# A change to a kernel

A Trainium2 kernel in raw Bass. Each change is traced through the code before it is run; then its result is given, and at the end why.

## The inputs

From the reference program:

~~~python
kernel_name = 'mk_metaformer_d2_conv_nchw256_r4_a5b920'
~~~

The reference program's inputs, by name, type and shape:

~~~text
x: float32 [16, 64, 56, 56]
L0_conv_w_l: float32 [1, 16, 3, 3, 3]
L0_conv_b_l: float32 [1]
L0_conv_w_r: float32 [1, 16, 3, 3, 3]
L0_conv_b_r: float32 [1]
L0_ffn_Wg: float32 [64, 8]
L0_ffn_bg: float32 [8]
L0_ffn_W1: float32 [8, 64, 256]
L0_ffn_b1: float32 [8, 256]
L0_ffn_W2: float32 [8, 256, 64]
L0_ffn_b2: float32 [8, 64]
L1_conv_weights: float32 [36864, 1]
L1_conv_real_scaling_factor: float32 [1, 64, 1, 1]
L1_ffn_Wr: float32 [64, 8]
L1_ffn_br: float32 [8]
L1_ffn_W1: float32 [8, 64, 128]
L1_ffn_b1: float32 [8, 128]
L1_ffn_W2: float32 [8, 128, 64]
L1_ffn_b2: float32 [8, 64]
L1_ffn_gamma: float32 [64]
L1_ffn_beta: float32 [64]
~~~

## The kernel

This version passes the check below. Parts that the changes do not touch are left out, as marked.

~~~python
from contextlib import ExitStack
import concourse.bass as bass
from concourse import mybir
F32 = mybir.dt.float32
F32R = mybir.dt.float32r
BF16 = mybir.dt.bfloat16
I32 = mybir.dt.int32
ALU = mybir.AluOpType
ACT = mybir.ActivationFunctionType
AX = mybir.AxisListType
P = 128
T, C, HH, WW = 16, 64, 56, 56
PIX = HH * WW
NP = T // 2
ROWS = 8
KT = HH // ROWS
NT = NP * KT
TW = ROWS * WW
SUB = 4
GW = TW // SUB
HALF = 16
E = 8
# ... lines 23 to 29 left out
ST = 32
DT = NT - ST
CHUNK = 8
NCH = ST // CHUNK
CG = CHUNK * SUB * 2
NPR = E * (E - 1) // 2
BT = 256
NB = -(-((ST * TW * 2 + NPR * (BT - 1)) // BT) // 4) * 4
ROWW = C + 2
SUBW = 2 * ROWW + 2 * E
# ... lines 40 to 42 left out
ROUND = 12582912.0
EPS_C, EPS_T = 1e-6, 1e-5
def build(nc, A, out):
    top = ExitStack()
    semaphores = []
    def sem(ctx, name):
        s = ctx.enter_context(nc.semaphore(name))
        semaphores.append(s)
        return s
    def sbuf(ctx, name, shape, dt=F32):
        return ctx.enter_context(nc.sbuf_tensor(name, shape, dt))
    def psum(ctx, name, shape, dt=F32):
        return ctx.enter_context(nc.psum_tensor(name, shape, dt))
# ... lines 56 to 59 left out
    Z = dram("scr_gated", [NT + 2 * KT, 4 * HALF, TW])
    XN2 = dram("scr_xn2", [DT, P, TW])
    WT = dram("scr_wtok", [DT, 2 * E, TW])
    ROWS_OF = dram("scr_rows", [ST, GW, SUB * SUBW])
    XS = dram("scr_sorted", [NB * BT, ROWW])
    YS = dram("scr_sorted_out", [NB * BT, C])
    PID = dram("scr_pair_of_block", [GW, 2], I32)
# ... lines 67 to 69 left out
    X = sbuf(top, "X", [P, NT, TW])
# ... lines 71 to 80 left out
    def wait(engine, s, value):
        if not isinstance(value, int) or value > 0:
            engine.wait_ge(s, value)
# ... lines 84 to 94 left out
        def __init__(self, ctx, tag, nx, nv, depth=2, group=0, xc=None, split=None):
# ... lines 96 to 178 left out
    with top:
        moe0 = ExitStack()
# ... lines 181 to 293 left out
                def _(dve):
                    dve.memset(EPS[:, 0:1], EPS_C).then_inc(eps_set, 1)
                    dve.memset(EPS[:, 1:2], EPS_T).then_inc(eps_set, 1)
                    def step(n, m):
                        ln.dve_newton(dve, n, m, EPS_C)
                        wait(dve, xn_stored[m % 4], 8 * (n - m % 4))
                        wait(dve, part_ready, n - 3)
                        wait(dve, added, n - 3)
                        ln.dve_scale(dve, n, m, xn[:, m % 4])
                    every_tile(dve, step, UNIT, 0)
                @block.gpsimd
                def _(pool):
                    pool.memset(zero[:], 0.0).then_inc(zero_set, 1)
                    def step(n, m):
                        pool.wait_ge(ln.normed, n + 1)
                        x = tile(X, n)
                        pool.tensor_tensor(x, x, xn[:, m % 4], ALU.add).then_inc(added, 1)
                    every_tile(pool, step, UNIT, 0)
        with ExitStack() as ctx:
# ... lines 313 to 319 left out
            with nc.Block() as block:
# ... lines 321 to 336 left out
                def _(pool):
                    pool.memset(gt[:], 0.0).then_inc(zeroed, 1)
                @block.vector
                def _(dve):
                    for h in range(2):
                        for r in (0, HH + 1):
                            dve.memset(pb[h][:, r, :], 0.0).then_inc(zeroed, 1)
                    dve.wait_ge(z_in, 16 * NP)
                    for k in range(KT):
                        for f in range(4):
                            dve.wait_ge(spread, 4 * k + f + 1)
                            dve.tensor_tensor(z[:, f, k], bps[:, f, 0:TW], z[:, f, k], ALU.mult).then_inc(gated, 1)
# ... lines 349 to 371 left out
                def _(act):
                    act.wait_ge(zeroed, 5)
                    act.wait_ge(loaded, 16 * (4 + NP))
                    for k in range(KT):
                        act.wait_ge(summed, k + 1)
                        if k >= 2:
                            act.wait_ge(spread, 4 * (k - 1))
                        act.activation(gt[0:2 * T, k % 2], gps[:, k % 2, 0:TW], ACT.Tanh, bias=gb[:]).then_inc(tanhed, 1)
        gates.close()
        LG = sbuf(moe0, "logits", [GW, DT * SUB * 2, E])
        pos = sbuf(moe0, "position", [GW, ST * SUB * 2], I32)
        pw = sbuf(moe0, "pair_weights", [GW, ST * SUB * 2, 2])
        hs = sbuf(moe0, "hidden", [P, 2 * CH0, 2, TW])
        onehot = hs[0:GW].rearrange("p k a w -> p (k a w)").bitcast(BF16)\
            .rearrange("p (c j g) -> p c j g", c=NCH, j=NPR)
        rank = sbuf(moe0, "rank", [GW, NCH, CG])
# ... lines 388 to 396 stand in the diff
            xn = sbuf(ctx, "xn2", [P, 4, TW])
            raw = sbuf(ctx, "rows", [GW, 2, SUB, SUBW])
            lgs = sbuf(ctx, "sparse_logits", [GW, 2, CG, E])
            down_from = sbuf(ctx, "down_from", [GW, CG, E])
            key = sbuf(ctx, "rank_key", [GW, CG, E])
            rest = sbuf(ctx, "rank_rest", [GW, CG, E])
            top = sbuf(ctx, "rank_top", [GW, 2, CG])
            who = sbuf(ctx, "rank_who", [GW, 2, CG])
            hi = sbuf(ctx, "rank_hi", [GW, CG])
# ... lines 406 to 421 stand in the diff
                    def load(n, b):
# ... lines 423 to 438 stand in the diff
                            load(n, n // 4 % 2)
                        if ST <= n - 5 < NT:
                            sp.wait_ge(ln.normed, n - 4)
                            sp.dma_start(XN2[n - 5 - ST], xn[:, (n - 5) % 4]).then_inc(xn_stored[(n - 5) % 4], 16)
                        if 0 <= n - 6 < ST:
                            sp.wait_ge(raw_done, 2 * (n - 6) + 2)
                            sp.dma_start(ROWS_OF[n - 6], raw[:, n % 2].rearrange("p s w -> p (s w)"))\
                                .then_inc(raw_stored[n % 2], 16)
                    for b in range(4):
# ... lines 448 to 467 stand in the diff
                            wait(pe, raw_done, 2 * n + h - 1)
                            for s in range(2):
                                cols = slice(GW * (2 * h + s), GW * (2 * h + s) + GW)
                                if n < ST:
                                    mm = pe.matmul(rows_half(h)[:, s], xn[:, n % 4, cols], rg[:], start=True, stop=True)
                                else:
# ... lines 474 to 485 stand in the diff
                def _(act):
                    def copy_rows(n):
                        wait(act, lg_done, n - 1)
                        wait(act, raw_stored[n % 2], 16 * (min(n, ST) // 2))
                        for h in range(2):
                            act.wait_ge(rows_ready, 2 * n + h + 1)
                            if n < ST:
                                act.activation(raw[:, n % 2, 2 * h:2 * h + 2], rows_half(h), ACT.Copy).then_inc(raw_done, 1)
                            else:
                                act.activation(raw[:, n % 2, 2 * h:2 * h + 2, 2 * ROWW:], rows_half(h)[:, :, 2 * ROWW:],
                                               ACT.Copy).then_inc(raw_done, 1)
                    for n in range(NT + 5):
                        if 0 <= n - 1 < NT:
                            ln.act_square(act, n - 1, n - 1)
                        if 0 <= n - 2 < NT:
# ... lines 501 to 515 stand in the diff
                            k = n % CHUNK * SUB * 2
                            to = lgs[:, n // CHUNK % 2, k:k + SUB * 2, :]
                        else:
                            to = LG[:, (n - ST) * SUB * 2:(n - ST + 1) * SUB * 2, :]
                        dve.tensor_tensor(to.rearrange("p (s i) e -> p s (i e)", i=2), raw[:, n % 2, :, 2 * ROWW:],
                                          bg[:].rearrange("p (s i) e -> p s (i e)", i=2), ALU.add).then_inc(lg_done, 1)
                    def norm(n):
                        ln.dve_newton(dve, n, n, EPS_T)
                        wait(dve, rows_ready, 2 * (n - 3))
# ... lines 525 to 527 left out
                    def rank_step(c, s):
                        L = lgs[:, c % 2]
# ... lines 530 to 555 left out
                        elif s == 13:
                            ins = dve.tensor_tensor(lo[:], who[:, 0], who[:, 1], ALU.min)
                        elif s == 14:
                            ins = dve.scalar_tensor_tensor(out=code[:], in0=hi[:], scalar=float(E), in1=lo[:],
                                                           op0=ALU.mult, op1=ALU.add)
                        elif s == 15:
                            ins = dve.tensor_tensor(onehot[:, c], code[:].unsqueeze(1).broadcast_to(table),
                                                    code_of[:].unsqueeze(2).broadcast_to(table), ALU.is_equal)
                        elif s == 16:
                            o = onehot[:, c].rearrange("p j g -> p (j g)")
                            ins = dve.tensor_tensor_scan(seen[:].rearrange("p j g -> p (j g)"), o, o, 0.0, ALU.add, ALU.max)
                        elif s == 17:
                            ins = dve.tensor_copy(ends[:, c], seen[:, :, CG - 1])
                        elif s == 18:
                            ins = dve.tensor_tensor(seen[:], seen[:], onehot[:, c], ALU.mult)
# ... lines 571 to 581 stand in the diff
                            keep_logits(n - 6)
                        c, k = divmod(n - CHUNK - 6, CHUNK)
                        if 0 <= c < NCH:
# ... lines 585 to 590 stand in the diff
        w2 = sbuf(moe0, "w2", [P, E, CH0, C])
        b1 = sbuf(moe0, "b1", [P, E, CH0])
        b2 = sbuf(moe0, "b2", [P, E])
        S = sbuf(moe0, "tokens", [P, 2, TW])
        WB = sbuf(moe0, "w_bc", [P, 2, E, TW])
        countdown = sbuf(moe0, "countdown", [GW, G, E])
# ... lines 597 to 604 left out
        ident = sbuf(moe0, "ident", [P, P])
        wst = sbuf(moe0, "w_stage", [GW, 2, SUB, 32])
        wtt = sbuf(moe0, "w_strips", [P, 2, GW])
        wps = psum(moe0, "w_psum", [P, 2, 512])
        consts, prepared, top2_done, tanh_done, transposed, copied = (
            sem(moe0, "p4_" + s) for s in ("consts", "prepared", "top2", "tanh", "transposed", "copied"))
        tok_in = [sem(moe0, f"p4_tok{b}") for b in range(2)]
        wb_in = [sem(moe0, f"p4_wb{b}") for b in range(2)]
        wt_stored = [sem(moe0, f"p4_wt_stored{b}") for b in range(2)]
        SN = E * CH0
        NU = DT // 2
        TOP2_STEPS = 17
        GAP_STEP = 11
# ... lines 618 to 620 left out
        def load_tokens(sp, n, b):
            sp.dma_start(S[:, b], XN2[bass.ds(n, 1)].rearrange("o p w -> (o p) w")).then_inc(tok_in[b], 16)
        def load_weights(sp, n, b):
            for a in range(2):
                sp.dma_start(WB[C * a:C * a + C, b], WT[bass.ds(n, 1), E * a:E * a + E]
                             .rearrange("o e w -> (o e) w").partition_broadcast(C)).then_inc(wb_in[b], 16)
        def store_weights(sp, u):
            for b in range(2):
                sp.wait_ge(copied, 2 * u + b + 1)
                for s in range(SUB):
                    sp.dma_start(WT[bass.ds(2 * u + b, 1), :, GW * s:GW * (s + 1)]
                                 .rearrange("o r w -> (o r) w"), wtt[32 * s:32 * s + 2 * E, b])\
                        .then_inc(wt_stored[b], 16)
        def transpose_weights(pe, u):
            pe.wait_ge(top2_done, TOP2_STEPS * (u + 1))
            wait(pe, copied, 2 * u)
            for b in range(2):
                pe.transpose(weights_psum(b), wst[:, b].rearrange("p s r -> p (s r)"), ident[0:GW, 0:GW])\
                    .then_inc(transposed, 1)
        def tanh(act, u):
            act.wait_ge(top2_done, TOP2_STEPS * u + GAP_STEP + 1)
            act.activation(th[:], gap[:], ACT.Tanh, scale=0.5).then_inc(tanh_done, 1)
        def copy_weights(act, u):
            for b in range(2):
                act.wait_ge(transposed, 2 * u + 2)
                wait(act, wt_stored[b], 16 * SUB * u)
                act.activation(wtt[:, b], weights_psum(b), ACT.Copy).then_inc(copied, 1)
# ... lines 648 to 651 left out
        def top2_step(dve, u, s):
            L = LG[:, bass.ds(u * G, G), :]
# ... lines 654 to 668 left out
            elif s == 5:
                ins = dve.scalar_tensor_tensor(out=rest[:], in0=chosen[:, 0], scalar=-3.0e38, in1=L,
                                               op0=ALU.mult, op1=ALU.add)
            elif s == GAP_STEP:
                ins = dve.tensor_tensor(gap[:], best[:, 0], best[:, 1], ALU.subtract)
            elif s in (12, 13):
                if s == 12:
                    dve.wait_ge(tanh_done, u + 1)
                ins = dve.tensor_scalar(w12[:, s - 12], th[:], 0.5 if s == 12 else -0.5, 0.5, ALU.mult, ALU.add)
            elif s in (14, 15):
                ins = dve.tensor_tensor(chosen[:, s - 14], chosen[:, s - 14],
                                        w12[:, s - 14].unsqueeze(2).broadcast_to(over), ALU.mult)
            else:
                wait(dve, transposed, 2 * u)
# ... lines 683 to 795 stand in the diff
            xs = sbuf(ctx, "block_tokens", [P, 2, BT])
            ys = sbuf(ctx, "block_out", [P, 2, BT])
            share = sbuf(ctx, "block_shares", [P, 4, 2, 2])
# ... lines 799 to 814 stand in the diff
            got = [sem(ctx, f"p4s_got{b}") for b in range(4)]
            D1 = NU // 2
            ONE = SUB * SUBW
# ... lines 818 to 843 left out
            def turned_at(u, k, late):
                g, r = divmod(16 * (u - D1) + k - 3 - late, 3)
                return g if r == 0 and 0 <= g < ST - 1 else None
# ... lines 847 to 874 stand in the diff
                                       yo[:, n % 2].rearrange("p s c -> p (s c)")).then_inc(y_out[n % 2], 16)
                    for b in range(2):
                        pool.wait_ge(y_out[b], 16 * NB // 2)
                    for k in range(ST):
                        wait(pool, turned, k - 3)
                        for g in range(SUB * 2):
                            i = SUB * 2 * k + g
                            pool.indirect_dma_start(gathered(k)[:, C * g:C * g + C], None, YS,
                                                    bass.IndirectOffsetOnAxis(pos[:, i:i + 1], 0)).then_inc(got[k % 4], 16)
                @block.sync
                def _(sp):
# ... lines 886 to 900 left out
                    def step(n, m):
# ... lines 902 to 905 left out
                            sp.wait_ge(turn, n + 2)
                            load_rows(n + 5, (m + 1) % 4)
# ... lines 908 to 914 stand in the diff
                            refill(u, b)
                    store_weights(sp, D1)
                    refill(D1 - 1, 0)
                    sp.wait_ge(pid_in, 16)
                    sp.wait_ge(sent, 16 * ST * SUB * 2)
# ... lines 920 to 933 left out
                def _(pe):
# ... lines 935 to 1008 left out
                    def step(n, m):
# ... lines 1010 to 1016 left out
                        for c in range(CH0):
                            if in_blocks(n):
# ... lines 1019 to 1025 stand in the diff
                    pe.wait_ge(weighted, E * 2 * D1)
                    tokens_wait(0, 0)
                    turn_tokens(0, 0)
# ... lines 1029 to 1039 left out
                def _(act):
# ... lines 1041 to 1062 left out
                    def step(n, m):
                        if in_blocks(n - 1):
                            block_out(n - 1, (m - 1) % 4)
# ... lines 1066 to 1071 stand in the diff
                    every_block(act, step)
                    for u in range(D1, NU):
                        body(u, u + 2 < NU, u + 1 < NU)
                @block.vector
                def _(dve):
                    def add_back(g):
                        dve.wait_ge(turned, g + 1)
# ... lines 1079 to 1106 left out
                    def weigh_rows(n, m):
                        dve.wait_ge(back, n + 1)
                        wait(dve, y_out[m % 2], 8 * (n - m % 2))
                        for s in range(2):
                            dve.tensor_scalar(part[:, m % 2, s], back_psum(s)[:, C:2 * C],
                                              share[:, m % 4, s, 1:2], None, ALU.mult).then_inc(part_done, 1)
                        for s in range(2):
                            dve.wait_ge(part_done, 2 * n + s + 1)
                            dve.scalar_tensor_tensor(out=yo[:, m % 2, s], in0=back_psum(s)[:, 0:C],
                                                     scalar=share[:, m % 4, s, 0:1], in1=part[:, m % 2, s],
                                                     op0=ALU.mult, op1=ALU.add).then_inc(yo_done, 1)
                    def step(n, m):
                        if in_blocks(n + 2):
# ... lines 1120 to 1125 stand in the diff
                    every_block(dve, step)
                    for u in range(D1, NU):
                        body(u, u + 2 < NU)
                    add_back(ST - 1)
        moe0.close()
        with ExitStack() as ctx:
# ... lines 1132 to 1139 left out
            cps = psum(ctx, "conv_psum", [P, 2, 512])
# ... lines 1141 to 1310 left out
                    def link(ins, mark=None):
                        steps[0] += 1
                        ins.then_inc(s_v, 1)
                        dve.wait_ge(s_v, steps[0])
                        marks[mark] = steps[0]
# ... lines 1316 to 1319 left out
                        link(dve.tensor_tensor(t3["shift"][:], src[:], bc(mx[:]), ALU.subtract), mark)
# ... lines 1321 to 1329 left out
                    link(dve.tensor_copy(t3["rank"][:], t3["iota"][:]))
# ... lines 1331 to 1362 left out
                def _(act):
                    for n, mark in enumerate(("exp1", "exp2")):
                        act.wait_ge(s_v, marks[mark])
                        act.activation(t3["ex"][:], t3["shift"][:], ACT.Exp).then_inc(s_a, 1)
                    act.wait_ge(s_v, marks["exp3"])
                    act.activation(ee[:], dd[:], ACT.Exp).then_inc(s_a, 1)
# ... lines 1369 to 1381 left out
                def _(pool):
                    pool.sem_clear(first_stages)
                @block.sync
                def _(sp):
                    sp.dma_start(wr[0:C, :], A["w_route"]).then_inc(consts, 16)
                    sp.dma_start(wr[C:P, :], A["w_route"]).then_inc(consts, 16)
                    sp.dma_start(br[:].rearrange("p a e -> p (a e)"), A["b_route"].partition_broadcast(NP))\
                        .then_inc(consts, 16)
                    sp.wait_ge(s_v, marks["out"])
                    sp.dma_start(IDX, pidi[:].rearrange("p a s -> p (a s)")).then_inc(s_out, 16)
                    sp.dma_start(WSEL, wsel[:].rearrange("p a s -> p (a s)")).then_inc(s_out, 16)
                    sp.wait_ge(s_out, 32)
# ... lines 1394 to 1455 left out
                    def load_tokens(p, b, k):
                        sp.dma_start(u[:, b, k], XN4[bass.ds(KT * p + k, 1)].rearrange("o p w -> (o p) w"))\
                            .then_inc(tok_in[b][k], 16)
# ... lines 1459 to 1571 left out
                def _(pool):
                    def second(p, k):
                        pool.wait_ge(q_done, KT * p + k + 1)
                        pool.tensor_tensor(sq[:, k], sq[:, k], r[:, k], ALU.mult).then_inc(q2_done, 1)
                    def pair(p, b, last):
                        for k in range(KT):
                            second(p, k)
                    every_pair(pool, pair)
# ... lines 1580 to 1639 left out
def kernel(**inputs):
# ... lines 1641 to 1645 left out
    def zeros(*shape):
        return np.zeros(shape, f)
# ... lines 1648 to 1650 left out
        for im in range(2):
# ... lines 1652 to 1671 left out
    for im in range(2):
        w_gate[im, :, im] = v["L0_ffn_Wg"]
        conv_w[im, :, :, im] = v["L1_conv_weights"].reshape(C, C, 9).transpose(1, 2, 0)
    rows_gate = zeros(P, SUBW)
    for im in range(2):
# ... lines 1677 to 1682 stand in the diff
    a["before"] = np.triu(np.ones((GW, GW), f), 1)
    first, second = v["L0_ffn_W1"], v["L0_ffn_W2"].reshape(E, CH0, P, C).transpose(0, 2, 1, 3)
    pair_w = zeros(NPR, P, PWC)
# ... lines 1686 to 1693 left out
    w1 = v["L0_ffn_W1"].transpose(1, 0, 2).reshape(C, E * H0)
# ... lines 1695 to 1707 left out
    block = np.kron(np.eye(2), np.ones((C, C))) / C
# ... lines 1709 to 1717 left out
~~~

## The check

Each version is built for the chip and then run in the instruction-level simulator with its race detector on. The run must end, and the outputs must be finite and agree with the reference within bounds. A version can fail by a data race, a semaphore race, a deadlock, NaN or inf, wrong values, a read of memory that it has not written, or a refusal by the build. The simulator fills memory that was never written with NaN and refuses most reads of bytes that still belong to an earlier tile.

## Change 1, to the kernel above

~~~diff
--- before.py
+++ after.py
@@ -388,9 +388,31 @@
         ends = sbuf(moe0, "scan_ends", [GW, NCH, NPR])
         gaps = sbuf(moe0, "pair_gap", [GW, NCH * CG])
         lower = sbuf(moe0, "first_is_lower", [GW, NCH * CG])
+        move = sbuf(moe0, "moved_rows", [GW, 2, 2, SUB * SUBW])
+        sent, fixed = sem(moe0, "p4s_sent"), sem(moe0, "p4s_fixed")
+        rows_in = [sem(moe0, f"p4s_rows{b}") for b in range(2)]
+        NJ = ST // 2
+        EARLY = 2
+        def fetch(pool, j):
+            wait(pool, sent, 16 * 2 * SUB * 2 * (j - 1))
+            pool.dma_start(move[:, j % 2], ROWS_OF[2 * j:2 * j + 2].rearrange("t p w -> p t w"))\
+                .then_inc(rows_in[j % 2], 16)
+        def send(pool, j):
+            pool.wait_ge(rows_in[j % 2], 16 * (j // 2 + 1))
+            rows_ = move[:, j % 2].rearrange("p t (s w) -> p (t s) w", w=SUBW)
+            for im in range(2):
+                at = ROWW * im + C
+                pool.tensor_copy(rows_[:, :, at:at + 2],
+                                 pw[:, 16 * j:16 * j + 16, :].rearrange("p (q i) v -> p q i v", i=2)[:, :, im])\
+                    .then_inc(fixed, 1)
+            pool.wait_ge(fixed, 2 * j + 2)
+            for g in range(16):
+                sub, im = divmod(g, 2)
+                pool.indirect_dma_start(XS, bass.IndirectOffsetOnAxis(pos[:, 16 * j + g:16 * j + g + 1], 0),
+                                        rows_[:, sub, ROWW * im:ROWW * im + ROWW], None).then_inc(sent, 16)
         with ExitStack() as ctx:
-            zs = sbuf(ctx, "shifted", [P, 2, 4, TW])
-            zo = sbuf(ctx, "own", [P, 2, 4, TW])
+            win = sbuf(ctx, "shifted_and_own", [P, 2, 4, TW])
+            sel = sbuf(ctx, "shift_sel", [P, P])
             rg = sbuf(ctx, "rows_gate", [P, SUBW])
             bg = sbuf(ctx, "b_gate", [GW, SUB * 2, E])
             code_of = sbuf(ctx, "pair_code", [GW, NPR])
@@ -406,16 +428,39 @@
             lo = sbuf(ctx, "rank_lo", [GW, CG])
             code = sbuf(ctx, "rank_code", [GW, CG])
             seen = sbuf(ctx, "rank_seen", [GW, NPR, CG])
+            lane = sbuf(ctx, "lane", [GW, 2])
+            before = sbuf(ctx, "before", [GW, GW])
+            ones = sbuf(ctx, "ones_gw", [GW, GW])
+            row = sbuf(ctx, "row_counts", [GW, NCH, NPR])
+            nb = sbuf(ctx, "pair_blocks", [GW, 3, NPR])
+            end_b = sbuf(ctx, "pair_end", [GW, NPR])
+            beg_b = sbuf(ctx, "pair_begin", [GW, NPR])
+            base = sbuf(ctx, "pair_base", [GW, NCH, NPR])
+            found = sbuf(ctx, "base_found", [GW, CG])
+            signed = sbuf(ctx, "half_tanh", [GW, NCH * CG])
+            thp = sbuf(ctx, "pair_tanh", [GW, NCH * CG])
+            past = sbuf(ctx, "pairs_past", [GW, NPR])
+            pidf = sbuf(ctx, "pair_of_block", [GW, 2])
+            pidi = sbuf(ctx, "pair_of_block_i", [GW, 2], I32)
             rps = psum(ctx, "rows_psum", [P, 2, 512])
-            ln = Norm(ctx, "ln2", 4, 2)
-            consts, zeroed, moved, added, rows_ready, raw_done, lg_done, rank_done = (
-                sem(ctx, "p3_" + s) for s in ("consts", "zeroed", "moved", "added", "rows_ready", "raw", "lg_done", "rank"))
+            dps = psum(ctx, "shift_psum", [P, 512])
+            ln = Norm(ctx, "ln2", 3, 2)
+            consts, prepared, shifted, added, rows_ready, raw_done, lg_done, rank_done = (
+                sem(ctx, "p3_" + s) for s in ("consts", "prepared", "shifted", "added", "rows_ready", "raw", "lg_done", "rank"))
+            place_done, counted, thp_done, pid_out = (sem(ctx, "p3_" + s) for s in ("place", "counted", "tanh", "pid"))
             z_in = [sem(ctx, f"p3_z{b}") for b in range(2)]
             xn_stored = [sem(ctx, f"p3_xn_stored{b}") for b in range(4)]
             raw_stored = [sem(ctx, f"p3_raw_stored{b}") for b in range(2)]
             RANK_STEPS = 20
+            RANKED = CHUNK * (NCH + 1) + 5
+            COUNT_STEPS, WEIGHT_STEPS, BASE_STEPS, PID_STEPS = 2, 3, 9, 5
+            BASED = COUNT_STEPS + WEIGHT_STEPS + BASE_STEPS
+            PLACED = BASED + 3 * NCH
+            PLACE_STEPS = PLACED + PID_STEPS
             def rows_half(h):
                 return rps[0:GW, h, 0:2 * SUBW].rearrange("p (s w) -> p s w", w=SUBW)
+            before_of = dps[0:GW, 0:NCH * NPR].rearrange("p (c j) -> p c j", j=NPR)
+            total_of = dps[0:GW, NCH * NPR:NCH * NPR + NPR]
             with nc.Block() as block:
                 @block.sync
                 def _(sp):
@@ -423,16 +468,18 @@
                         def gated(tile_of, a, c0, c1):
                             return Z[tile_of:tile_of + 4, 2 * HALF * a + c0:2 * HALF * a + c1].rearrange("k c w -> c k w")
                         left, right = (0, HALF), (HALF, 2 * HALF)
-                        for a in range(2):
-                            sp.dma_start(zo[C * a:C * a + 2 * HALF, b], gated(n + KT, a, 0, 2 * HALF)).then_inc(z_in[b], 16)
-                        sp.dma_start(zs[0:HALF, b], gated(n + KT, 1, *left)).then_inc(z_in[b], 16)
-                        sp.dma_start(zs[HALF:2 * HALF, b], gated(n, 1, *right)).then_inc(z_in[b], 16)
-                        sp.dma_start(zs[C:C + HALF, b], gated(n + 2 * KT, 0, *left)).then_inc(z_in[b], 16)
-                        sp.dma_start(zs[C + HALF:C + 2 * HALF, b], gated(n + KT, 0, *right)).then_inc(z_in[b], 16)
+                        sp.dma_start(win[C:P, b], Z[n + KT:n + KT + 4].rearrange("k c w -> c k w")).then_inc(z_in[b], 16)
+                        sp.dma_start(win[0:HALF, b], gated(n + KT, 1, *left)).then_inc(z_in[b], 16)
+                        sp.dma_start(win[HALF:2 * HALF, b], gated(n, 1, *right)).then_inc(z_in[b], 16)
+                        sp.dma_start(win[2 * HALF:3 * HALF, b], gated(n + 2 * KT, 0, *left)).then_inc(z_in[b], 16)
+                        sp.dma_start(win[3 * HALF:C, b], gated(n + KT, 0, *right)).then_inc(z_in[b], 16)
+                    sp.dma_start(sel[:], A["shift_sel"]).then_inc(consts, 16)
                     sp.dma_start(rg[:], A["rows_gate"]).then_inc(consts, 16)
                     sp.dma_start(bg[:].rearrange("p s e -> p (s e)"), A["b_gate"].partition_broadcast(GW))\
                         .then_inc(consts, 16)
                     sp.dma_start(code_of[:], A["pair_code"].partition_broadcast(GW)).then_inc(consts, 16)
+                    sp.dma_start(before[:], A["before"]).then_inc(consts, 16)
+                    sp.dma_start(lane[:], A["lane"]).then_inc(consts, 16)
                     for n in range(NT + 6):
                         if n % 4 == 0 and n < NT:
                             wait(sp, added, n - 4)
@@ -448,20 +495,38 @@
                         sp.wait_ge(xn_stored[b], 16 * DT // 4)
                     for b in range(2):
                         sp.wait_ge(raw_stored[b], 16 * ST // 2)
+                    sp.wait_ge(place_done, PLACE_STEPS)
+                    sp.dma_start(PID, pidi[:]).then_inc(pid_out, 16)
+                    sp.wait_ge(pid_out, 16)
                 @block.gpsimd
                 def _(pool):
-                    for b in range(2):
-                        for a in range(2):
-                            pool.memset(zs[C * a + 2 * HALF:C * (a + 1), b], 0.0).then_inc(zeroed, 1)
-                    pool.wait_ge(zeroed, 8 + E)
-                    for n in range(NT):
-                        if n % 4 == 0:
-                            pool.wait_ge(z_in[n // 4 % 2], 96 * (n // 8 + 1))
-                        d = zs[:, n // 4 % 2, n % 4]
-                        pool.tensor_tensor(d, d, zo[:, n // 4 % 2, n % 4], ALU.subtract).then_inc(moved, 1)
+                    def stored_rows(j):
+                        for b in range(2):
+                            pool.wait_ge(raw_stored[b], 16 * (j + 1))
+                    stored_rows(0)
+                    fetch(pool, 0)
+                    for j in range(EARLY):
+                        stored_rows(j + 1)
+                        fetch(pool, j + 1)
+                        pool.wait_ge(place_done, BASED + 3 * (2 * j // CHUNK) + 3)
+                        send(pool, j)
                 @block.tensor
                 def _(pe):
-                    pe.wait_ge(consts, 48)
+                    pe.wait_ge(consts, 96)
+                    def shift(n):
+                        if n % 4 == 0:
+                            pe.wait_ge(z_in[n // 4 % 2], 80 * (n // 8 + 1))
+                        pe.matmul(dps[:, 0:TW], sel[:], win[:, n // 4 % 2, n % 4], start=True, stop=True).then_inc(shifted, 1)
+                    def count_rows():
+                        pe.wait_ge(place_done, COUNT_STEPS)
+                        for c in range(NCH):
+                            mm = pe.matmul(before_of[:, c], before[:], row[:, c], start=True, stop=(c == 0))
+                            for d in range(c):
+                                mm = pe.matmul(before_of[:, c], ones[:], row[:, d], start=False, stop=(d == c - 1))
+                        for c in range(NCH):
+                            mm = pe.matmul(total_of, ones[:], row[:, c], start=(c == 0), stop=(c == NCH - 1))
+                        mm.then_inc(counted, 1)
+                        pe.wait_ge(place_done, BASED)
                     def rows_of(n):
                         pe.wait_ge(ln.normed, n + 1)
                         for h in range(2):
@@ -474,12 +539,17 @@
                                     mm = pe.matmul(rows_half(h)[:, s, 2 * ROWW:], xn[:, n % 4, cols], rg[:, 2 * ROWW:],
                                                    start=True, stop=True)
                             mm.then_inc(rows_ready, 1)
+                    shift(0)
                     for n in range(NT + 4):
                         if 0 <= n - 2 < NT:
                             ln.pe_var(pe, n - 2, n - 2)
                         if n < NT:
                             pe.wait_ge(added, n + 1)
                             ln.pe_centre(pe, n, n, tile(X, n))
+                        if n == RANKED + 2:
+                            count_rows()
+                        if n + 1 < NT:
+                            shift(n + 1)
                         if 0 <= n - 4 < NT:
                             rows_of(n - 4)
                 @block.scalar
@@ -501,15 +571,16 @@
                             ln.act_seed(act, n - 2, n - 2, 1)
                         if 0 <= n - 5 < NT:
                             copy_rows(n - 5)
+                        if n == RANKED:
+                            act.wait_ge(rank_done, RANK_STEPS * NCH)
+                            act.activation(thp[:], gaps[:], ACT.Tanh, scale=0.5).then_inc(thp_done, 1)
                 @block.vector
                 def _(dve):
-                    for b in range(2):
-                        for a in range(2):
-                            dve.memset(zo[C * a + 2 * HALF:C * (a + 1), b], 0.0).then_inc(zeroed, 1)
                     for e in range(E):
-                        dve.memset(down_from[:, :, e], float(E - e)).then_inc(zeroed, 1)
-                    dve.wait_ge(zeroed, 8 + E)
-                    dve.wait_ge(consts, 48)
+                        dve.memset(down_from[:, :, e], float(E - e)).then_inc(prepared, 1)
+                    dve.memset(ones[:], 1.0).then_inc(prepared, 1)
+                    dve.wait_ge(prepared, E + 1)
+                    dve.wait_ge(consts, 96)
                     def keep_logits(n):
                         dve.wait_ge(raw_done, 2 * n + 2)
                         if n < ST:
@@ -571,11 +642,73 @@
                         else:
                             ins = dve.tensor_reduce(rank[:, c], seen[:].rearrange("p j g -> p g j"), AX.X, ALU.add)
                         ins.then_inc(rank_done, 1)
+                    def place_step(s):
+                        if s == 0:
+                            dve.wait_ge(rank_done, RANK_STEPS * NCH)
+                        wait(dve, place_done, s)
+                        b = s - COUNT_STEPS - WEIGHT_STEPS
+                        c, t = divmod(s - BASED, 3)
+                        k, v = divmod(s - PLACED, 2)
+                        if s == 0:
+                            ins = dve.tensor_copy(row[:, :, 0], ends[:, :, 0])
+                        elif s == 1:
+                            ins = dve.tensor_tensor(row[:, :, 1:], ends[:, :, 1:], ends[:, :, :NPR - 1], ALU.subtract)
+                        elif s == 2:
+                            dve.wait_ge(thp_done, 1)
+                            ins = dve.scalar_tensor_tensor(out=signed[:], in0=lower[:], scalar=-0.5, in1=thp[:],
+                                                           op0=ALU.add, op1=ALU.mult)
+                        elif s == 3:
+                            ins = dve.tensor_scalar(pw[:, :, 0], signed[:], 0.5, None, ALU.add)
+                        elif s == 4:
+                            ins = dve.tensor_scalar(pw[:, :, 1], signed[:], -1.0, 0.5, ALU.mult, ALU.add)
+                        elif b == 0:
+                            dve.wait_ge(counted, 1)
+                            ins = dve.tensor_scalar(nb[:, 0], total_of, 1.0 / BT, 0.5 - 0.5 / BT, ALU.mult, ALU.add)
+                        elif b == 1:
+                            ins = dve.tensor_scalar(nb[:, 1], nb[:, 0], ROUND, None, ALU.add)
+                        elif b == 2:
+                            ins = dve.tensor_scalar(nb[:, 2], nb[:, 1], -ROUND, None, ALU.add)
+                        elif b == 3:
+                            ins = dve.tensor_tensor_scan(end_b[:], nb[:, 2], nb[:, 2], 0.0, ALU.add, ALU.max)
+                        elif b == 4:
+                            ins = dve.tensor_tensor(beg_b[:], end_b[:], nb[:, 2], ALU.subtract)
+                        elif b == 5:
+                            ins = dve.tensor_scalar(beg_b[:], beg_b[:], float(BT), -1.0, ALU.mult, ALU.add)
+                        elif b == 6:
+                            ins = dve.tensor_copy(base[:, :, 0], before_of[:, :, 0])
+                        elif b == 7:
+                            ins = dve.tensor_tensor(base[:, :, 1:], before_of[:, :, 1:], ends[:, :, :NPR - 1], ALU.subtract)
+                        elif b == 8:
+                            ins = dve.tensor_tensor(base[:], base[:], beg_b[:].unsqueeze(1).broadcast_to([GW, NCH, NPR]),
+                                                    ALU.add)
+                        elif s < PLACED and t == 0:
+                            ins = dve.tensor_tensor(seen[:], onehot[:, c],
+                                                    base[:, c].unsqueeze(2).broadcast_to([GW, NPR, CG]), ALU.mult)
+                        elif s < PLACED and t == 1:
+                            ins = dve.tensor_reduce(found[:], seen[:].rearrange("p j g -> p g j"), AX.X, ALU.add)
+                        elif s < PLACED:
+                            ins = dve.tensor_tensor(pos[:, CG * c:CG * c + CG], found[:], rank[:, c], ALU.add)
+                        elif k < 2 and v == 0:
+                            ins = dve.tensor_scalar(past[:], end_b[:], lane[:, k:k + 1], None, ALU.is_le)
+                        elif k < 2:
+                            ins = dve.tensor_reduce(pidf[:, k:k + 1], past[:], AX.X, ALU.add)
+                        else:
+                            ins = dve.tensor_scalar(pidi[:], pidf[:], float(NPR - 1), None, ALU.min)
+                        ins.then_inc(place_done, 1)
+                    def placed_at(n):
+                        if n == RANKED + 1:
+                            return range(0, COUNT_STEPS + WEIGHT_STEPS)
+                        if n == RANKED + 2:
+                            return range(COUNT_STEPS + WEIGHT_STEPS, BASED + 3)
+                        if RANKED + 3 <= n < RANKED + 2 + NCH:
+                            c = n - RANKED - 2
+                            return range(BASED + 3 * c, BASED + 3 * c + 3)
+                        return range(PLACED, PLACE_STEPS) if n == RANKED + 2 + NCH else range(0)
                     for n in range(NT + 6):
                         if n < NT:
                             x = tile(X, n)
-                            dve.wait_ge(moved, n + 1)
-                            dve.tensor_tensor(x, x, zs[:, n // 4 % 2, n % 4], ALU.add).then_inc(added, 1)
+                            dve.wait_ge(shifted, n + 1)
+                            dve.tensor_tensor(x, x, dps[:, 0:TW], ALU.add).then_inc(added, 1)
                         if 0 <= n - 3 < NT:
                             norm(n - 3)
                         if 0 <= n - 6 < NT:
@@ -585,6 +718,8 @@
                             for s in range(RANK_STEPS):
                                 if s * CHUNK // RANK_STEPS == k:
                                     rank_step(c, s)
+                        for s in placed_at(n):
+                            place_step(s)
         first_stages = range(semaphores[1].num, semaphores[-1].num + 1)
         G = 2 * SUB * 2
         w1 = sbuf(moe0, "w1", [P, E * H0])
@@ -683,113 +818,6 @@
                 ins = dve.tensor_tensor(stage_of_experts(), by_tile(chosen[:, 0]), by_tile(chosen[:, 1]), ALU.add)
             ins.then_inc(top2_done, 1)
         with ExitStack() as ctx:
-            lane = sbuf(ctx, "lane", [GW, 2])
-            before = sbuf(ctx, "before", [GW, GW])
-            ones = sbuf(ctx, "ones_gw", [GW, GW])
-            row = sbuf(ctx, "row_counts", [GW, NCH, NPR])
-            nb = sbuf(ctx, "pair_blocks", [GW, 3, NPR])
-            end_b = sbuf(ctx, "pair_end", [GW, NPR])
-            beg_b = sbuf(ctx, "pair_begin", [GW, NPR])
-            base = sbuf(ctx, "pair_base", [GW, NCH, NPR])
-            look = sbuf(ctx, "base_lookup", [GW, 2, NPR, CG])
-            found = sbuf(ctx, "base_found", [GW, 2, CG])
-            signed = sbuf(ctx, "half_tanh", [GW, NCH * CG])
-            thp = sbuf(ctx, "pair_tanh", [GW, NCH * CG])
-            past = sbuf(ctx, "pairs_past", [GW, 2, NPR])
-            pidf = sbuf(ctx, "pair_of_block", [GW, 2])
-            pidi = sbuf(ctx, "pair_of_block_i", [GW, 2], I32)
-            cps = psum(ctx, "counts_psum", [P, 2, 512])
-            rank_in, v_done, counted, thp_done, pid_out = (
-                sem(ctx, "p3b_" + s) for s in ("in", "v", "counted", "tanh", "pid"))
-            marks = {}
-            with nc.Block() as block:
-                @block.vector
-                def _(dve):
-                    steps = [0]
-                    def link(ins, mark=None):
-                        steps[0] += 1
-                        ins.then_inc(v_done, 1)
-                        dve.wait_ge(v_done, steps[0])
-                        marks[mark] = steps[0]
-                    for e in range(E):
-                        dve.memset(countdown[:, :, e], float(E - e)).then_inc(prepared, 1)
-                    dve.memset(wst[:], 0.0).then_inc(prepared, 1)
-                    dve.wait_ge(prepared, E + 1)
-                    link(dve.memset(ones[:], 1.0))
-                    link(dve.tensor_copy(row[:, :, 0], ends[:, :, 0]))
-                    link(dve.tensor_tensor(row[:, :, 1:], ends[:, :, 1:], ends[:, :, :NPR - 1], ALU.subtract), "rows")
-                    for s in range(GAP_STEP + 1):
-                        top2_step(dve, 0, s)
-                    before_of = cps[0:GW, 0, 0:NCH * NPR].rearrange("p (c j) -> p c j", j=NPR)
-                    dve.wait_ge(rank_in, 32)
-                    dve.wait_ge(counted, 2)
-                    link(dve.tensor_scalar(nb[:, 0], cps[0:GW, 1, 0:NPR], 1.0 / BT, 0.5 - 0.5 / BT, ALU.mult, ALU.add))
-                    link(dve.tensor_scalar(nb[:, 1], nb[:, 0], ROUND, None, ALU.add))
-                    link(dve.tensor_scalar(nb[:, 2], nb[:, 1], -ROUND, None, ALU.add))
-                    link(dve.tensor_tensor_scan(end_b[:], nb[:, 2], nb[:, 2], 0.0, ALU.add, ALU.max), "ends")
-                    link(dve.tensor_tensor(beg_b[:], end_b[:], nb[:, 2], ALU.subtract))
-                    link(dve.tensor_scalar(beg_b[:], beg_b[:], float(BT), -1.0, ALU.mult, ALU.add))
-                    link(dve.tensor_copy(base[:, :, 0], before_of[:, :, 0]))
-                    link(dve.tensor_tensor(base[:, :, 1:], before_of[:, :, 1:], ends[:, :, :NPR - 1], ALU.subtract))
-                    link(dve.tensor_tensor(base[:], base[:], beg_b[:].unsqueeze(1).broadcast_to([GW, NCH, NPR]), ALU.add))
-                    for s in range(GAP_STEP + 1, TOP2_STEPS):
-                        top2_step(dve, 0, s)
-                    for c in range(NCH):
-                        link(dve.tensor_tensor(look[:, c % 2], onehot[:, c],
-                                               base[:, c].unsqueeze(2).broadcast_to([GW, NPR, CG]), ALU.mult))
-                        link(dve.tensor_reduce(found[:, c % 2], look[:, c % 2].rearrange("p j g -> p g j"), AX.X, ALU.add))
-                        link(dve.tensor_tensor(pos[:, CG * c:CG * c + CG], found[:, c % 2], rank[:, c], ALU.add))
-                    for k in range(2):
-                        link(dve.tensor_scalar(past[:, k], end_b[:], lane[:, k:k + 1], None, ALU.is_le))
-                        link(dve.tensor_reduce(pidf[:, k:k + 1], past[:, k], AX.X, ALU.add))
-                    link(dve.tensor_scalar(pidi[:], pidf[:], float(NPR - 1), None, ALU.min), "pid")
-                    dve.wait_ge(thp_done, 1)
-                    link(dve.scalar_tensor_tensor(out=signed[:], in0=lower[:], scalar=-0.5, in1=thp[:],
-                                                  op0=ALU.add, op1=ALU.mult))
-                    link(dve.tensor_scalar(pw[:, :, 0], signed[:], 0.5, None, ALU.add))
-                    link(dve.tensor_scalar(pw[:, :, 1], signed[:], -1.0, 0.5, ALU.mult, ALU.add))
-                    for s in range(TOP2_STEPS):
-                        top2_step(dve, 1, s)
-                @block.tensor
-                def _(pe):
-                    pe.wait_ge(rank_in, 32)
-                    pe.wait_ge(v_done, marks["rows"])
-                    o = cps[0:GW, 0, 0:NCH * NPR].rearrange("p (c j) -> p c j", j=NPR)
-                    for c in range(NCH):
-                        mm = pe.matmul(o[:, c], before[:], row[:, c], start=True, stop=(c == 0))
-                        for d in range(c):
-                            mm = pe.matmul(o[:, c], ones[:], row[:, d], start=False, stop=(d == c - 1))
-                    mm.then_inc(counted, 1)
-                    for c in range(NCH):
-                        mm = pe.matmul(cps[0:GW, 1, 0:NPR], ones[:], row[:, c], start=(c == 0), stop=(c == NCH - 1))
-                    mm.then_inc(counted, 1)
-                    pe.wait_ge(consts, 80)
-                    transpose_weights(pe, 0)
-                @block.scalar
-                def _(act):
-                    tanh(act, 0)
-                    act.activation(thp[:], gaps[:], ACT.Tanh, scale=0.5).then_inc(thp_done, 1)
-                    copy_weights(act, 0)
-                    tanh(act, 1)
-                @block.sync
-                def _(sp):
-                    sp.dma_start(before[:], A["before"]).then_inc(rank_in, 16)
-                    sp.dma_start(lane[:], A["lane"]).then_inc(rank_in, 16)
-                    sp.dma_start(ident[:], A["ident"]).then_inc(consts, 16)
-                    for b in range(2):
-                        load_tokens(sp, b, b)
-                    sp.dma_start(w1[:], A["w1"]).then_inc(consts, 16)
-                    sp.dma_start(b1[:], A["b1"]).then_inc(consts, 16)
-                    sp.dma_start(w2[:], A["w2"]).then_inc(consts, 16)
-                    sp.dma_start(b2[:], A["b2"]).then_inc(consts, 16)
-                    store_weights(sp, 0)
-                    for b in range(2):
-                        sp.wait_ge(wt_stored[b], 16 * SUB)
-                        load_weights(sp, b, b)
-                    sp.wait_ge(v_done, marks["pid"])
-                    sp.dma_start(PID, pidi[:]).then_inc(pid_out, 16)
-                    sp.wait_ge(pid_out, 16)
-        with ExitStack() as ctx:
             pr = sbuf(ctx, "weighted", [P, 2, TW])
             wpb = sbuf(ctx, "block_weights", [P, 4, PWC])
             tkb = sbuf(ctx, "block_rows", [P, 4, 2, ROWW])
@@ -799,16 +827,13 @@
             part = sbuf(ctx, "block_part", [P, 2, 2, C])
             yo = sbuf(ctx, "block_rows_out", [P, 2, 2, C])
             pidr = sbuf(ctx, "pair_of_block_r", [1, 2 * GW], I32)
-            move = sbuf(ctx, "moved_rows", [GW, 2, 2, SUB * SUBW])
             hp = psum(ctx, "hidden_psum", [P, 2, 2, 512])
             yp = psum(ctx, "y_psum", [P, 2, 512])
             up_done, gelu_done, down_done, weighted, summed = (
                 sem(ctx, "p4_" + s) for s in ("up", "gelu", "down", "weighted", "summed"))
-            pid_in, sent, fixed, turned, turned_in = (
-                sem(ctx, "p4s_" + s) for s in ("pid", "sent", "fixed", "turned", "turned_added"))
+            pid_in, turned, turned_in = (sem(ctx, "p4s_" + s) for s in ("pid", "turned", "turned_added"))
             turn, share_done, xs_done, b_up, b_gelu, b_down, ys_done, back, part_done, yo_done = (
                 sem(ctx, "p4s_" + s) for s in ("turn", "share", "xs", "up", "gelu", "down", "ys", "back", "part", "yo"))
-            rows_in = [sem(ctx, f"p4s_rows{b}") for b in range(2)]
             wp_in = [sem(ctx, f"p4s_w{b}") for b in range(4)]
             tk_in = [sem(ctx, f"p4s_tok{b}") for b in range(4)]
             y_out = [sem(ctx, f"p4s_y{b}") for b in range(2)]
@@ -847,28 +872,10 @@
             with nc.Block() as block:
                 @block.gpsimd
                 def _(pool):
-                    def fetch(j):
-                        wait(pool, sent, 16 * 2 * SUB * 2 * (j - 1))
-                        pool.dma_start(move[:, j % 2], ROWS_OF[2 * j:2 * j + 2].rearrange("t p w -> p t w"))\
-                            .then_inc(rows_in[j % 2], 16)
-                    def send(j):
-                        pool.wait_ge(rows_in[j % 2], 16 * (j // 2 + 1))
-                        rows_ = move[:, j % 2].rearrange("p t (s w) -> p (t s) w", w=SUBW)
-                        for im in range(2):
-                            at = ROWW * im + C
-                            pool.tensor_copy(rows_[:, :, at:at + 2],
-                                             pw[:, 16 * j:16 * j + 16, :].rearrange("p (q i) v -> p q i v", i=2)[:, :, im])\
-                                .then_inc(fixed, 1)
-                        pool.wait_ge(fixed, 2 * j + 2)
-                        for g in range(16):
-                            sub, im = divmod(g, 2)
-                            pool.indirect_dma_start(XS, bass.IndirectOffsetOnAxis(pos[:, 16 * j + g:16 * j + g + 1], 0),
-                                                    rows_[:, sub, ROWW * im:ROWW * im + ROWW], None).then_inc(sent, 16)
-                    fetch(0)
-                    for j in range(ST // 2):
-                        if j + 1 < ST // 2:
-                            fetch(j + 1)
-                        send(j)
+                    for j in range(EARLY, NJ):
+                        if j + 1 < NJ:
+                            fetch(pool, j + 1)
+                        send(pool, j)
                     for n in range(NB):
                         pool.wait_ge(yo_done, 2 * n + 2)
                         pool.dma_start(YS.rearrange("(n p s) c -> n p (s c)", p=P, s=2)[n],
@@ -908,7 +915,18 @@
                         if in_blocks(n + 3):
                             wait(sp, ys_done, n)
                             load_block(n + 3, (m + 3) % 4)
+                    sp.dma_start(w1[:], A["w1"]).then_inc(consts, 16)
+                    for b in range(2):
+                        load_tokens(sp, b, b)
+                    sp.dma_start(b1[:], A["b1"]).then_inc(consts, 16)
+                    sp.dma_start(ident[:], A["ident"]).then_inc(consts, 16)
+                    sp.dma_start(w2[:], A["w2"]).then_inc(consts, 16)
+                    sp.dma_start(b2[:], A["b2"]).then_inc(consts, 16)
                     sp.dma_start(pidr[:], PID.rearrange("(o p) k -> o (p k)", o=1)).then_inc(pid_in, 16)
+                    store_weights(sp, 0)
+                    for b in range(2):
+                        sp.wait_ge(wt_stored[b], 16 * SUB)
+                        load_weights(sp, b, b)
                     for u in units(sp, D1 - 1):
                         store_weights(sp, u + 1)
                         for b in range(2):
@@ -1019,7 +1037,9 @@
                                 block_down(n, m, c)
                         if in_blocks(n - 1):
                             turn_out(n - 1, (m - 1) % 4)
+                    pe.wait_ge(consts, 80)
                     ups(0, 0, 0)
+                    transpose_weights(pe, 0)
                     for u in units(pe, D1 - 1):
                         body(u)
                     body(D1 - 1, ahead=False)
@@ -1066,6 +1086,10 @@
                         for c in range(CH0):
                             if in_blocks(n + 1):
                                 block_gelu(n + 1, m + 1, c)
+                    tanh(act, 0)
+                    act.wait_ge(consts, 80)
+                    copy_weights(act, 0)
+                    tanh(act, 1)
                     dense_before(act, body)
                     for c in range(CH0):
                         block_gelu(0, 0, c)
@@ -1120,6 +1144,14 @@
                             keep_tokens(n + 2, m + 2)
                         if in_blocks(n - 1):
                             weigh_rows(n - 1, (m - 1) % 4)
+                    for e in range(E):
+                        dve.memset(countdown[:, :, e], float(E - e)).then_inc(prepared, 1)
+                    dve.memset(wst[:], 0.0).then_inc(prepared, 1)
+                    dve.wait_ge(prepared, E + 1)
+                    for u in range(2):
+                        for s in range(TOP2_STEPS):
+                            top2_step(dve, u, s)
+                    dve.wait_ge(consts, 80)
                     dense_before(dve, body)
                     keep_tokens(0, 0)
                     keep_tokens(1, 1)
@@ -1677,6 +1709,11 @@
         rows_gate[C * im:C * im + C, ROWW * im:ROWW * im + C] = np.eye(C)
     rows_gate[:, 2 * ROWW:] = w_gate.reshape(P, 2 * E)
     a["rows_gate"] = rows_gate
+    shift_sel = zeros(2, 2, 2 * HALF, 2, C)
+    for im in range(2):
+        shift_sel[0, im, :, im, :2 * HALF] = np.eye(2 * HALF)
+        shift_sel[1, im, :, im, :2 * HALF] = -np.eye(2 * HALF)
+    a["shift_sel"] = shift_sel.reshape(P, P)
     pairs = [(x, y) for x in range(E) for y in range(x + 1, E)]
     a["pair_code"] = np.array([(E - x) * E + E - y for x, y in pairs], f)
     a["lane"] = np.arange(2 * GW, dtype=f).reshape(GW, 2)
~~~

### Trace

1. The diff in order.
 - Adds `move`, `sent`, `fixed`, `rows_in`, `fetch`, `send`, `EARLY = 2` in `moe0`.
 - Replaces `zs`/`zo` by `win`; adds `sel`, the placement buffers and the PSUM tensor `dps`; cuts `Norm` from 4 to 3.
 - New semaphores `prepared`, `shifted`, `place_done`, `counted`, `thp_done`, `pid_out`.
 - SP loads change to 5 window DMAs and 6 constant DMAs, plus the `PID` store.
 - Pool fetches and sends pairs 0 and 1 early. PE gains `shift` and `count_rows`. ACT gains `thp`. DVE gains `place_step`/`placed_at`.
 - The middle block is removed; its loads other than `before` and `lane`, top-2, `tanh(0)`, `tanh(1)` and transpose go to the next block. Host adds `shift_sel`.

2. Sizes: TW=448, GW=112, NT=56, ST=32, CG=64, NPR=28, NCH=4, SUBW=148. RANKED=45, BASED=14, PLACED=26, PLACE_STEPS=31.

3. Does the shift matrix give the old values? `shift_sel[0, im, :, im, :32] = eye` is row 32im+r, column 64im+r; the negative half is row 64+32im+r. The matmul is lhsT.T @ rhs, so out[64im+r] = win[32im+r] − win[64+32im+r], zero elsewhere. Old `zs[0:16]`, `[16:32]`, `[64:80]`, `[80:96]` are now `win` 0, 16, 32, 48 with the same sources. Old `zo[64a:64a+32]` came from Z rows 32a..32a+31, which now land at partitions 64+32a. The values agree, and all 128 partitions are written.

4. Window semaphores: 5 DMAs give 80, matching `80 * (n // 8 + 1)`. For n=8, SP waits `added` 4, so tiles 0 to 3 were consumed by PE before half 0 is overwritten. At n=52, half 1, PE waits 560 = 7 loads. Constants: 6 × 16 = 96, as waited by PE and DVE.

5. `dps` is a single bank. Can PE overwrite tile n while DVE reads it? `shift(n + 1)` follows `pe.wait_ge(added, n + 1)`, and `added` is incremented by the DVE instruction that reads `dps`. DVE waits `shifted` n+1. The two engines never meet in that bank. DVE takes one PSUM input and one SBUF input, which is legal.

6. Does the 3-deep ring deadlock? The class body is left out. If centre(n) needs tile n−3 normalised, that is `norm(n-3)` in DVE trip n, after add(n), which needs only `shift(n)` from PE trip n−1. `norm(n-3)` needs pe_var(n−3), in PE trip n−1. No cycle. PSUM at one bank per slot: 2 + 1 + 3 + 2 = 8, against 2 + 4 + 2 before.

7. The SP loop against `shift`: `shift(8)` in PE trip 7 needs `load(8)`, behind SP trip 7, which waits `raw_done` 4. That is tile 1, multiplied in PE trip 5 and copied by ACT in trip 6, which needs PE no further than trip 6. Near the end, SP trip 51 waits `normed` 47, DVE trip 49, ahead of PE trip 51's `shift(52)`. Closed.

8. The special trips. The last rank steps (c=3, k=7, s=18, 19) are in DVE trip 45; ACT trip 45 waits `rank_done` 80 after `copy_rows(40)`. DVE trip 45 needs ACT work from trip 44 only. DVE trip 46 does steps 0 to 4, step 2 waiting `thp_done` 1. PE trip 47 waits `added` 48, then `place_done` 2. DVE trip 47 adds tile 47, does `norm(44)` and `keep_logits(41)` (raw from ACT trip 46), then step 5 waits `counted`. PE reaches the count because `norm(44)` precedes step 5. No cycle.

9. The counting groups: columns 0..111 and 112..139 of one bank. The Trainium skill's PSUM page says a starting matmul clears the bits of the whole bank, not data. Each `before_of[:, c]` group is complete before the next starts, so nothing partial is lost. `total_of` runs last. Readers are steps 5, 11 and 12; PE waits `place_done` 14 before `shift(48)`. `ones`, `before` and `row` are ordered by `prepared`, `consts` 96 and `place_done` 2.

10. `place_step` branches: steps 5 to 13 are b=0 to 8; 14 to 25 are three per chunk; 26 to 30 give `pidf` and `pidi`. `placed_at` gives 0–4, 5–16, 17–19, 20–22, 23–25, 26–30 at trips 46 to 51. Each step waits for its predecessor, so one `found`, one `past` and the reused `seen` are safe. The last rank reader of `seen` is covered by `rank_done` 80.

11. Does Pool fetch rows not yet stored? `stored_rows(j)` waits 16(j+1) on both parities, tiles 2j and 2j+1. The skill's DMA page warns that two DMAs in flight on one semaphore can satisfy such a wait early. Here `copy_rows` waits `raw_stored[n % 2]` for the previous store of that parity before writing `raw`, so only one is in flight. Closed.

12. Sends: trip j=0 fetches 1, waits `place_done` 17 (chunk 0 of `pos`, all `pw`), and sends 16 DMAs to 256. Trip j=1 fetches 2 only after `sent` 256, freeing `move[:, 0]`; 2//8=0 keeps the wait at 17. In the next block j=2 fetches 3 after `sent` 512, then waits `rows_in[0]` 32. The total is 4096, as SP waits. The buffers and semaphores live in `moe0`, so the next block's fetches and sends use the same memory and counts.

13. SBUF: `zs`/`zo` gave back 14336 bytes; `move` takes 9472, `sel` 512, placement about 4800. Growth is about 0.4 KiB while printed tensors sum near 188600 of about 212992 bytes. Norm's and other hidden buffers prevent a total, but the growth is small.

14. Moved prologue. SP issues 5 constant loads (80), then waits `copied`. DVE completes top-2 for u=0 after `tanh(0)`; PE transposes at `top2_done` 17; ACT copies, then `tanh(1)` waits 29, by which time u=0 has read `th`. DVE u=1 waits `tanh_done` 2. SP stores after `copied`, and reads WT only after 64. PE's `ups(0,0,0)` comes first, behind `consts` 80; its body is left out, but the token loads precede SP's blocking store. `wst` rewriting waits `transposed` 2. No cycle is visible.

15. Names: `consts` and `prepared` are rebound only after the earlier block. `marks = {}` is removed; the routing stage's `link` uses `marks`, whose definition there would lie in left-out lines. `first_stages` now includes `sent`, `fixed` and `rows_in`; the printed clear comes after `moe0.close()`, and all three have been waited in full. `onehot` in `hs` is last read before the block that writes `hidden`.

16. No fault is established. The riskiest new access is the shared bank `dps` at trip 47, closed by `pe.wait_ge(added, n + 1)` before the count and `pe.wait_ge(place_done, BASED)` after it. Remaining doubt lies in unseen Norm and routing lines. The forecast is that it passes.

Verdict before the run: it passes the check (chance of passing: 82 in 100).

### Result

The version passed the check. It also gave the right result on a Trainium2 chip.

## Why change 1 passed

A near version failed with a data race:

~~~text
PsumBankConflict: PSUM bank conflict (core 0): Activation READ(rows_psum) and the earlier PE WRITE(rows_psum) both use PSUM bank 0, partitions 0-31, and nothing orders them: the earlier instruction is PE instruction #1181 and engine Activation is only synchronized with PE instructions through #1167.
Prior Instruction I-2452 :  PE Matmult out=[dt.float32@rows_psum_set+408:[[1024, 112], [1, 28]]] in=[dt.float32@row_counts_set+84:[[112, 112], [1, 28]], dt.float32@ones_gw_set:[[112, 112], [1, 112]]] start_tensor_calc=False stop_tensor_calc=True tile_size=(128, 128) tile_position=(0, 0)  update:S[p3_counted]++1
[cut]
~~~

From that version to this one:

~~~diff
--- before.py
+++ after.py
@@ -458,9 +458,8 @@
             PLACED = BASED + 3 * NCH
             PLACE_STEPS = PLACED + PID_STEPS
-            COUNT_AT = 2 * SUBW
             def rows_half(h):
                 return rps[0:GW, h, 0:2 * SUBW].rearrange("p (s w) -> p s w", w=SUBW)
-            before_of = rps[0:GW, 0, COUNT_AT:COUNT_AT + NCH * NPR].rearrange("p (c j) -> p c j", j=NPR)
-            total_of = rps[0:GW, 0, COUNT_AT + NCH * NPR:COUNT_AT + NCH * NPR + NPR]
+            before_of = dps[0:GW, 0:NCH * NPR].rearrange("p (c j) -> p c j", j=NPR)
+            total_of = dps[0:GW, NCH * NPR:NCH * NPR + NPR]
             with nc.Block() as block:
                 @block.sync
@@ -528,4 +527,5 @@
                             mm = pe.matmul(total_of, ones[:], row[:, c], start=(c == 0), stop=(c == NCH - 1))
                         mm.then_inc(counted, 1)
+                        pe.wait_ge(place_done, BASED)
                     def rows_of(n):
                         pe.wait_ge(ln.normed, n + 1)
@@ -544,9 +544,9 @@
                         if 0 <= n - 2 < NT:
                             ln.pe_var(pe, n - 2, n - 2)
-                        if n == RANKED + 2:
-                            count_rows()
                         if n < NT:
                             pe.wait_ge(added, n + 1)
                             ln.pe_centre(pe, n, n, tile(X, n))
+                        if n == RANKED + 2:
+                            count_rows()
                         if n + 1 < NT:
                             shift(n + 1)
~~~

The easiest place to break is the count matmuls, because they borrow a PSUM bank from a running pipeline. In the near version they wrote `rps` bank 0 from column 296. The last one, I-2452, updates `p3_counted` and writes 28 columns at 408 = 296 + 112, which is `total_of`. ACT's `copy_rows` reads the same bank for the row tiles. It waits for `lg_done`, `raw_stored` and `rows_ready`, and none of these covers the count. The message says that ACT was synchronized only through PE #1167 while the write was #1181. The likely read is `copy_rows(42)`; the message does not name the tile. The columns are disjoint, but the Trainium skill's PSUM page makes bank × quadrant the unit of conflict, and the message applies it.

Here `before_of` and `total_of` lie in `dps`, whose only reader is DVE. At PE trip 47, `pe.wait_ge(added, n + 1)` waits for 48, so DVE has finished reading tile 47's shift before `count_rows()` writes. DVE waits for `counted` before reading the counts. `pe.wait_ge(place_done, BASED)` holds `shift(48)` until 14 steps are done, past the last count reader, step 12. Keeping the old call position or dropping the `BASED` wait with `dps` was not run; by the code, each would leave an access to `dps` unordered.

The trace in hindsight. The forecast was right. Step 9, with steps 5 and 8, decided it: one bank, DVE as its reader, `added` 48 before the count and `place_done` 14 after it. Step 16 names the same place as the riskiest. Recounting gives the same 80, 96 and 560, the ranges 0–4 to 26–30, `place_done` 17, `sent` 4096 and eight PSUM banks. Step 6 rests on the left-out Norm body. Step 13's printed sum depends on `CH0`, whose definition is left out; 188600 fits `CH0` = 2. Step 14 leans on the unseen `ups`, and step 15 on unseen `marks` lines. The pass settles those doubts for build and simulator, and the chip gave the right result.

To carry over. When a side computation borrows a PSUM bank from a running pipeline, list every engine that reads or writes any column of that bank, and check a wait before the first borrowed write and another before the pipeline writes again. Between two engines in one bank and quadrant, disjoint columns give no protection.
